# A change to a kernel

A Trainium2 kernel in Tile. Each change is traced through the code before it is run; then its result is given, and at the end why.

## The inputs

From the reference program:

~~~python
kernel_name = 'mk_pixart_seq_d4_seqx_r8_29a4b3'
~~~

The reference program's inputs, by name, type and shape:

~~~text
x: float32 [128, 64, 128]
ctx_1024: float32 [128, 64, 128]
cond_1024: float32 [128, 128]
L0_xcond_Wq: float32 [128, 128]
L0_xcond_bq: float32 [128]
L0_xcond_Wkv: float32 [128, 256]
L0_xcond_bkv: float32 [256]
L0_xcond_Wp: float32 [128, 128]
L0_xcond_bp: float32 [128]
L0_xcond_Wss_q: float32 [128, 256]
L0_xcond_bss_q: float32 [256]
L0_xcond_Wss_kv: float32 [128, 256]
L0_xcond_bss_kv: float32 [256]
L1_xcond_W_mod: float32 [128, 768]
L1_xcond_b_mod: float32 [768]
L1_xcond_W_qkv: float32 [128, 384]
L1_xcond_b_qkv: float32 [384]
L1_xcond_W_proj: float32 [128, 128]
L1_xcond_b_proj: float32 [128]
L1_xcond_W_qc: float32 [128, 128]
L1_xcond_b_qc: float32 [128]
L1_xcond_W_kvc: float32 [128, 256]
L1_xcond_b_kvc: float32 [256]
L1_xcond_W_cproj: float32 [128, 128]
L1_xcond_b_cproj: float32 [128]
L1_xcond_W_mlp1: float32 [128, 512]
L1_xcond_b_mlp1: float32 [512]
L1_xcond_W_mlp2: float32 [512, 128]
L1_xcond_b_mlp2: float32 [128]
L2_xcond_w_ada: float32 [128, 1152]
L2_xcond_b_ada: float32 [1152]
L2_xcond_w_qkv: float32 [128, 384]
L2_xcond_b_qkv: float32 [384]
L2_xcond_w_so: float32 [128, 128]
L2_xcond_b_so: float32 [128]
L2_xcond_w_q: float32 [128, 128]
L2_xcond_b_q: float32 [128]
L2_xcond_w_kv: float32 [128, 256]
L2_xcond_b_kv: float32 [256]
L2_xcond_w_co: float32 [128, 128]
L2_xcond_b_co: float32 [128]
L2_xcond_w_m1: float32 [128, 1024]
L2_xcond_b_m1: float32 [1024]
L2_xcond_w_m2: float32 [512, 128]
L2_xcond_b_m2: float32 [128]
L3_xcond_adaln_w: float32 [128, 768]
L3_xcond_adaln_b: float32 [768]
L3_xcond_qkv_w: float32 [128, 384]
L3_xcond_qkv_b: float32 [384]
L3_xcond_sa_proj_w: float32 [128, 128]
L3_xcond_sa_proj_b: float32 [128]
L3_xcond_q_w: float32 [128, 128]
L3_xcond_q_b: float32 [128]
L3_xcond_kv_w: float32 [128, 256]
L3_xcond_kv_b: float32 [256]
L3_xcond_ca_proj_w: float32 [128, 128]
L3_xcond_ca_proj_b: float32 [128]
L3_xcond_fc1_w: float32 [128, 512]
L3_xcond_fc1_b: float32 [512]
L3_xcond_fc2_w: float32 [512, 128]
L3_xcond_fc2_b: float32 [128]
~~~

## The kernel

This version passes the check below. Parts that the changes do not touch are left out, as marked.

~~~python
import math
import random
from contextlib import ExitStack
import concourse.bass as bass
import concourse.tile as tile
from concourse import mybir
from concourse.masks import make_identity
from concourse._compat import with_exitstack
F32 = mybir.dt.float32
AF = mybir.ActivationFunctionType
ALU = mybir.AluOpType
AX = mybir.AxisListType
P = 128
B, S, D = 128, 64, 128
NH, HD = 16, 8
NG = 4
CB = 8
T = CB * S
NCHUNK = B // CB
NT = T // P
NPAIR = CB // 2
N_ATTN = 7
TOPK = 16
MLP = 512
LANES = 8
NJ = MLP // P
TRIES = 48
NSOME = 30
NQBD, NPROB, NVAL = 3, 8, 4
SCALE = 1.0 / math.sqrt(HD)
REC_HI, REC_LO = 2.0**64, 2.0**-100
GONE = -(2.0**126)
BIASES = [
    ("L0_xcond_bss_q", 2), ("L0_xcond_bss_kv", 2), ("L1_xcond_b_mod", 6),
    ("L2_xcond_b_ada", 9), ("L3_xcond_adaln_b", 6),
    ("L0_xcond_bq", 1), ("L0_xcond_bkv", 2), ("L0_xcond_bp", 1),
    ("L1_xcond_b_qkv", 3), ("L1_xcond_b_proj", 1), ("L1_xcond_b_qc", 1),
    ("L1_xcond_b_kvc", 2), ("L1_xcond_b_cproj", 1), ("L1_xcond_b_mlp1", 4), ("L1_xcond_b_mlp2", 1),
    ("L2_xcond_b_qkv", 3), ("L2_xcond_b_so", 1), ("L2_xcond_b_q", 1),
    ("L2_xcond_b_kv", 2), ("L2_xcond_b_co", 1), ("L2_xcond_b_m1", 8), ("L2_xcond_b_m2", 1),
    ("L3_xcond_qkv_b", 3), ("L3_xcond_sa_proj_b", 1), ("L3_xcond_q_b", 1),
    ("L3_xcond_kv_b", 2), ("L3_xcond_ca_proj_b", 1), ("L3_xcond_fc1_b", 4), ("L3_xcond_fc2_b", 1),
]
NBIAS = sum(n for _, n in BIASES)
CONDS = [
    ("L0q", "L0_xcond_Wss_q", "L0_xcond_bss_q", "scale shift"),
    ("L0kv", "L0_xcond_Wss_kv", "L0_xcond_bss_kv", "scale shift"),
    ("L1", "L1_xcond_W_mod", "L1_xcond_b_mod", "shift scale gate shift scale gate"),
    ("L2", "L2_xcond_w_ada", "L2_xcond_b_ada", "shift scale gate shift scale gate shift scale half"),
    ("L3", "L3_xcond_adaln_w", "L3_xcond_adaln_b", "shift scale gate shift scale gate"),
]
WEIGHTS = [
# ... lines 53 to 63 left out
MIXED = {
# ... lines 65 to 68 left out
PLAIN = [
# ... lines 70 to 73 left out
GATES = [
# ... lines 75 to 82 left out
PE, DVE, ACT, POOL, SP = "PE", "DVE", "ACT", "POOL", "SP"
class Planned:
    def __init__(self, make, kind, turn):
        self.make, self.kind, self.turn = make, kind, turn
        self.real, self.writer, self.readers, self.ops, self.end = None, None, [], [], 0.0
        self.taken = False
    def __call__(self):
        if self.real is None:
            self.real = self.make()
        return self.real
class Operation:
    def __init__(self, engine, cost, latency, tiles, needs, give, bulk, table, small, within):
        self.engine, self.cost, self.latency = engine, cost, latency
        self.tiles, self.needs, self.give, self.bulk = tiles, needs, give, bulk
        self.table, self.small, self.within = table, small, within
        self.end, self.after = None, []
        self.missing = sum(d.end is None for d in needs)
        self.ready = 0.0
        for d in needs:
            d.after.append(self)
            if d.end is not None:
                self.ready = max(self.ready, d.end + (Plan.HOP if d.engine != engine else 0.0))
class Plan:
    SPARE = 4
    HOP = 150.0
    SWITCH = 1300.0
    IDLE = 1000.0
    SHAPE = 95.0
    BLOCK = 256
    FETCH = 3400.0
    def __init__(self, tc, slots, warm, seed):
        self.tc, self.last, self.warm, self.random = tc, {}, warm, random.Random(seed)
        self.size = slots
        self.free = {kind: [(0.0, k) for k in range(n)] for kind, n in slots.items()}
        self.made, self.next_turn = {}, {}
        self.engine_free = dict.fromkeys((PE, DVE, ACT, POOL, SP), 0.0)
        self.ops = None
        self.table = None
        self.small, self.blocks = 0, [(k, -self.FETCH) for k in range(0, self.BLOCK, 32)]
    def tile(self, make, kind, bufs=None):
        if kind not in self.free:
            self.free[kind] = [(0.0, k) for k in range(bufs)]
        turn = None
        if bufs is not None:
            turn = self.made.get(kind, 0)
            self.made[kind] = turn + 1
        return Planned(make, kind, turn)
    def kept(self, real):
        t = Planned(None, None, None)
        t.real, t.taken = real, True
        return t
    def op(self, engine, cost, outs, ins, give, latency=0.0, bulk=False, table=None, small=0, within=False):
        tiles = list(dict.fromkeys([*outs, *ins]))
        needs = {}
        for t in tiles:
            if t.writer is not None:
                needs[t.writer] = True
        for t in outs:
            needs.update(dict.fromkeys(t.readers))
        o = Operation(engine, cost * self.random.uniform(0.99, 1.01), latency, tiles, needs, give, bulk, table, small, within)
        for t in outs:
            t.writer, t.readers = o, []
        for t in ins:
            if t not in outs:
                t.readers.append(o)
        for t in tiles:
            t.ops.append(o)
        self.ops.append(o)
    def start(self, o, first=True):
        at = self.engine_free[o.engine]
# ... lines 153 to 156 left out
        at = max(at, o.ready)
# ... lines 158 to 169 left out
                if len(self.free[kind]) < len(tiles) + (0 if first or kind != "some" else self.SPARE):
# ... lines 171 to 180 left out
        return at
    def late(self, o, at, keep=False):
        total = 0.0
        for k, (used, asked) in enumerate(self.blocks):
            waits, n = 0.0, o.small
            while used + n >= self.BLOCK:
                n -= self.BLOCK - used
                there = at + waits + o.cost * (1 - n / o.small)
                waits += max(0.0, asked + self.FETCH - there)
                used, asked = 0, max(there, asked + self.FETCH)
# ... lines 191 to 194 left out
    PSUM = ("mm", "ps", "po")
    def led(self, p, seen, want):
        if p.end is not None or p in seen:
            return True
        if not all(self.led(d, seen, want) for d in p.needs):
            return False
        seen.add(p)
        for t in p.tiles:
            if not t.taken and t not in want.setdefault(t.kind, []):
                want[t.kind].append(t)
        return True
    def give_out(self, o, at):
        idle, fresh = at - self.engine_free[o.engine], None
        for t in [t for tiles in o.want.values() for t in tiles]:
# ... lines 209 to 237 left out
    def in_turn(self, give):
        traced = self.tc.nc.cur_bb.bb.instructions
        n = len(traced)
        give()
        behind = mybir.DependencyInfo(mybir.DependencyClass.NoSync, mybir.DependencyReason.DATA)
        for i in self.tc.nc.cur_bb.bb.instructions[n:]:
            if i.engine in self.last:
                self.tc.add_manual_dep(i, self.last[i.engine], behind, reason="in turn")
            self.last[i.engine] = i.name
    WINDOW, AHEAD = 80, 40
    def run(self, lanes, count, ahead=()):
        todo = [[] for _ in lanes] + [[(-1, o) for o in ahead]]
        chunk = 0
        while True:
            for n, write in enumerate(lanes):
                if len(todo[n]) <= self.AHEAD and chunk < count:
                    self.ops = []
                    write(chunk)
                    todo[n] += [(chunk, o) for o in self.ops]
                    chunk += 1
            best = None
            oldest = min((ops[0][0] for ops in todo[: len(lanes)] if ops), default=None)
            for n, ops in enumerate(todo):
                for i, (c, o) in enumerate(ops[: self.WINDOW]):
                    if o.missing or best and max(o.ready, self.engine_free[o.engine]) > best[0][0]:
                        continue
                    at = self.start(o, c == oldest or o.within)
                    if at is not None and (best is None or (at, o.bulk, c >= 0, i, c) < best[0]):
                        best = (at, o.bulk, c >= 0, i, c), n, i, o
            if best is None:
                return math.inf if any(todo) else max(self.engine_free.values())
            (at, *_), n, i, o = best
            del todo[n][i]
            self.give_out(o, at)
@with_exitstack
def kernel_body(ctx: ExitStack, tc: tile.TileContext, ins: dict, out: bass.AP, nchunk: int = NCHUNK):
    nc = tc.nc
    const = ctx.enter_context(tc.tile_pool(name="const", bufs=1))
    ps_mm = ctx.enter_context(tc.tile_pool(name="ps_mm", bufs=3, space=bass.MemoryType.PSUM))
    ps_s = ctx.enter_context(tc.tile_pool(name="ps_s", bufs=2, space=bass.MemoryType.PSUM))
    ps_o = ctx.enter_context(tc.tile_pool(name="ps_o", bufs=1, space=bass.MemoryType.PSUM))
    def mm_tile(name):
        return ps_mm.tile([P, T], F32, tag="mm", name=name)
    def mixed(to, of):
        nc.vector.tensor_copy(
            to.rearrange("p (g d h) -> p g h d", g=NG, h=4), of.rearrange("p (g h d) -> p g h d", g=NG, h=4)
        )
    ident = const.tile([P, P], F32, name="ident")
    make_identity(nc, ident)
    ones = const.tile([P, P], F32, name="ones")
    nc.gpsimd.memset(ones, 1.0)
    minus_half = const.tile([P, NT], F32, name="minus_half")
    nc.gpsimd.memset(minus_half, -0.5)
    cond_in = const.tile([P, D], F32, name="cond_in")
    bias_in = const.tile([NBIAS, P], F32, name="bias_in")
    bias = const.tile([P, NBIAS], F32, name="bias")
    mixed_bias = const.tile([P, NBIAS], F32, name="mixed_bias")
    bm1h = const.tile([P, NJ], F32, name="bm1h")
    scT = const.tile([P, B], F32, name="scT")
    dram = ctx.enter_context(tc.tile_pool(name="dram", bufs=1, space=bass.MemoryType.DRAM))
    gates_dram = [dram.tile([B, 2, D], F32, name=f"gates{n}") for n in range(len(GATES))]
    mods, W, plain, col, at = {}, {}, {}, {}, 0
    for name, n in BIASES:
        col[name] = at
        at += n
    for key, _, _, kinds in CONDS:
        for i, kind in enumerate(kinds.split()):
            if kind in ("scale", "shift"):
                mods[key, i] = const.tile([P, B], F32, name=f"mod_{key}_{i}")
    for name, k, n in WEIGHTS:
        W[name] = const.tile([P, n] if k == 1 else [P, k, n], F32, name=f"w_{name}")
    for name, *_ in PLAIN:
        plain[name] = const.tile([P, D], F32, name=f"plain_{name}")
    def bvec(name, i=0):
        return bias[:, col[name] + i : col[name] + i + 1]
    def bmix(name):
        return mixed_bias[:, col[name] : col[name] + 1]
    def prepare(plan, ready, all_of_it, vblocks, queries, pool):
        plan.ops = []
        op = plan.op
        def clear(kind, cost, give):
            t = plan.tile(lambda: None, kind)
            op(POOL, cost, [t], [], lambda: give(t.slot))
            return t
        def clear_values(k):
            nc.gpsimd.memset(vblocks[k], 0.0)
            for b in range(2):
                nc.gpsimd.memset(vblocks[k][b * S : (b + 1) * S, :, :, b, HD : HD + 1], 1.0)
        cleared = [clear("qbd", 1800, lambda k: nc.gpsimd.memset(queries[k], 0.0)) for _ in range(plan.size["qbd"])]
        cleared += [clear("values", 1500, clear_values) for _ in range(plan.size["values"])]
        if not all_of_it:
            op(SP, 1, ready, cleared, lambda: None)
            return plan.ops
        def scratch(width):
            t = plan.tile(lambda: pool[t.slot][:, :width], "some")
            return t
        def mm(name):
            return plan.tile(lambda: mm_tile(name), "mm")
        ci, bi, th, mb, ph, biases = plan.kept(True), plan.kept(True), scratch(D), scratch(P), mm("ph"), plan.kept(True)
        op(SP, 500, [ci], [], lambda: nc.sync.dma_start(out=cond_in, in_=ins["cond_1024"]), 2000)
        op(SP, 500, [bi], [], lambda: nc.sync.dma_start(out=bias_in, in_=ins["biases"]), 2000)
        op(DVE, 290, [mb], [bi], lambda: mixed(mb()[:NBIAS], bias_in))
        def turn_biases():
            nc.tensor.transpose(ph()[:, :NBIAS], bias_in, ident[:NBIAS, :NBIAS])
            nc.tensor.transpose(ph()[:, P : P + NBIAS], mb()[:NBIAS], ident[:NBIAS, :NBIAS])
        def keep_biases():
            nc.vector.tensor_copy(bias, ph()[:, :NBIAS])
            nc.vector.tensor_copy(mixed_bias, ph()[:, P : P + NBIAS])
            at = col["L2_xcond_b_m1"]
            nc.vector.tensor_scalar(bm1h, bias[:, at : at + NJ], 0.5, None, ALU.mult)
        op(PE, 400, [ph], [bi, mb], turn_biases)
        op(DVE, 600, [biases], [ph], keep_biases)
        pc = mm("pc")
        op(ACT, 320, [th], [ci], lambda: nc.scalar.activation(th(), cond_in, AF.Tanh, scale=0.5))
        def silu():
            nc.vector.scalar_tensor_tensor(th(), th(), 1.0, cond_in, ALU.add, ALU.mult)
            nc.vector.tensor_scalar_mul(th(), th(), 0.5)
        op(DVE, 520, [th], [th, ci], silu)
        op(PE, 220, [pc], [th], lambda: nc.tensor.transpose(pc()[:, :P], th(), ident))
        sc = plan.kept(True)
        op(DVE, 290, [sc], [pc], lambda: nc.vector.tensor_copy(scT, pc()[:, :P]))
        def spread_bias(p, bname, i, start):
            r = col[bname] + i
            nc.tensor.matmul(p, lhsT=ident[:NBIAS, r : r + 1].to_broadcast([NBIAS, P]), rhs=bias_in, start=start, stop=True)
        def added(p, w, b, bv):
            if w is not None:
                nc.tensor.matmul(p, lhsT=bvec(*bv).to_broadcast([P, P]), rhs=W[w], start=True, stop=False)
            spread_bias(p, b, 0, w is None)
        for layer in range(4):
# ... lines 367 to 381 left out
                    def products(p=p, cw=cw, those=those):
                        for i, _ in those:
                            nc.tensor.matmul(
                                p()[:, i * P : (i + 1) * P], lhsT=cw()[:, i * P : (i + 1) * P], rhs=scT, start=True, stop=True
                            )
                    def keep(p=p, those=those, key=key, i0=i0, bname=bname):
                        for i, kind in those:
                            b, one = bvec(bname, i0 + i), (1.0, ALU.add) if kind == "scale" else (None,)
                            nc.vector.tensor_scalar(mods[key, i0 + i], p()[:, i * P : (i + 1) * P], b, one[0], ALU.add, *one[1:])
# ... lines 391 to 407 left out
                    def order(raw=raw, name=name, m=m):
                        for i in range(0, m, P):
                            mixed(W[name][:, i : i + P], raw()[:, i : i + P])
# ... lines 411 to 419 left out
            for name, w, b, bv in PLAIN:
                if name.startswith(of):
                    p, done = mm("pb"), plan.kept(True)
                    op(PE, 450, [p], [ready_w[w], bi, biases], lambda p=p, w=w, b=b, bv=bv: added(p()[:, :D], w, b, bv), bulk=late)
                    op(ACT, 300, [done], [p], lambda p=p, name=name: nc.scalar.copy(plain[name], p()[:, :D]), bulk=late)
                    parts.append(done)
            for n, (key, i, w, b, bv) in enumerate(GATES):
                if key != of:
                    continue
                bname, kinds = next((bname, kinds.split()) for k, _, bname, kinds in CONDS if k == key)
                cw, g, p, done = weights[key, i - i % 4], scratch(2 * D), mm("pg"), plan.kept(True)
                def products(cw=cw, i=i, p=p, bname=bname, w=w, b=b, bv=bv):
                    nc.tensor.matmul(
                        p()[:, :D], lhsT=scT, rhs=cw()[:, i % 4 * P : (i % 4 + 1) * P], start=True, stop=False
                    )
                    spread_bias(p()[:, :D], bname, i, False)
                    added(p()[:, D : 2 * D], w, b, bv)
                def keep(g=g, p=p, half=kinds[i] == "half"):
                    nc.vector.tensor_copy(g()[:, :D], p()[:, :D])
                    nc.vector.tensor_tensor(g()[:, D:], g()[:, :D], p()[:, D : 2 * D], ALU.mult)
                    if half:
                        nc.vector.tensor_scalar_mul(g()[:, :D], g()[:, :D], 0.5)
                op(PE, 900, [p], [cw, sc, bi, biases, *([ready_w[w]] if w else [])], products, bulk=late)
                op(DVE, 600, [g], [p], keep, bulk=late)
                op(SP, 400, [done], [g], lambda n=n, g=g: nc.sync.dma_start(
                    out=gates_dram[n].rearrange("b k d -> b (k d)"), in_=g()
                ), 2500, bulk=late)
                parts.append(done)
            op(SP, 1, [ready[layer]], parts, lambda: None)
        return plan.ops
    x_flat = ins["x"].rearrange("b s d -> (b s) d")
    c_flat = ins["ctx_1024"].rearrange("b s d -> (b s) d")
    o_flat = out.rearrange("b s d -> (b s) d")
    def by_batch(m, c):
        return m[:, c * CB : (c + 1) * CB].unsqueeze(2).to_broadcast([P, CB, S])
    def b3(t):
        return t.rearrange("p (b s) -> p b s", b=CB)
    HW = HD + 1
    def lane(n, plan, work, safe, acc, ready, vblocks, queries, pool):
        op, layer = plan.op, [0]
        def wop(engine, cost, outs, takes, *rest, **how):
            op(engine, cost, outs, [*takes, ready[layer[0]]], *rest, **how)
        def sb(shape, tag, bufs=1):
            name = f"{tag}{n}"
            return plan.tile(lambda: work.tile(shape, F32, tag=name, name=name, bufs=bufs), name, bufs)
        def mm(name):
            return plan.tile(lambda: mm_tile(name), "mm")
        def shared(shape, tag):
            return plan.tile(lambda: work.tile(shape, F32, tag=tag, name=tag, bufs=plan.size[tag]), tag)
        def some(shape):
            def make():
                a = pool[t.slot]
                return a.rearrange("p (a b) -> p a b", a=shape[1]) if len(shape) == 3 else (
                    a.rearrange("p (a b c) -> p a b c", a=shape[1], b=shape[2]) if len(shape) == 4 else a
                )
            t = plan.tile(make, "some")
            return t
        if not safe:
            sums = [plan.kept(a) for a in acc]
        def load(src, c, tag=None, behind=()):
            t = sb([P, NT, D], "x") if tag == "x" else some([P, NT, D])
            op(SP, 900, [t], behind, lambda: nc.sync.dma_start(
                out=t(), in_=src[c * T : (c + 1) * T, :].rearrange("(t p) d -> p t d", p=P)
            ), 4000)
            return t
        def flip(x, name):
            p = mm(name)
            def turn():
                for t in range(NT):
                    nc.tensor.transpose(p()[:, t * P : (t + 1) * P], x()[:, t, :], ident)
            op(PE, 460, [p], [x], turn)
            return p
        def moments(x):
            parts = sb([P, NT, 3], "parts")
            def stats():
                for t in range(0, NT, 2):
                    nc.vector.bn_stats(
                        parts()[:, t : t + 2, :].rearrange("p t k -> p (t k)"),
                        x()[:, t : t + 2, :].rearrange("p t d -> p d t"),
                    )
            op(DVE, 740, [parts], [x], stats)
            return parts
# ... lines 502 to 508 left out
            def norm():
                for t in range(NT):
                    nc.vector.tensor_scalar(
                        xn()[:, t, :], x()[:, t, :], mv()[:, t, 1:2], rstd()[:, t : t + 1], ALU.subtract, ALU.mult
                    )
            op(DVE, 1480, [xn], [x, mv, rstd], norm)
            return flip(xn, "pn")
        def modulate(h, pn, scale, shift, c):
            wop(DVE, 690, [h], [pn], lambda: nc.vector.tensor_tensor(b3(h()), b3(pn()), by_batch(scale, c), ALU.mult))
            op(POOL, 1080, [h], [h], lambda: nc.gpsimd.tensor_tensor(b3(h()), b3(h()), by_batch(shift, c), ALU.add))
        def ln(x, eps, scale=None, shift=None, c=None):
            mv = moments(x)
            pn = normal(x, mv, eps)
            h = some([P, T])
            if scale is None:
                op(ACT, 585, [h], [pn], lambda: nc.scalar.copy(h(), pn()))
            else:
                modulate(h, pn, scale, shift, c)
            return h, mv
        def attention(hq, hkv, wq, bq, wk, wv, topk=False):
            taken = plan.kept(True)
            pk = mm("pk")
            wop(PE, 865, [pk], [hkv], lambda: nc.tensor.matmul(pk(), lhsT=wk, rhs=hkv(), start=True, stop=True))
            kT = some([P, T])
            op(ACT, 585, [kT], [pk], lambda: nc.scalar.copy(kT(), pk()))
            pq, qbd = mm("pq"), plan.tile(lambda: queries[qbd.slot], "qbd")
            wop(PE, 865, [pq, qbd, taken], [hq], lambda: nc.tensor.matmul(pq(), lhsT=wq, rhs=hq(), start=True, stop=True))
            qT = some([P, T])
            op(ACT, 590, [qT, qbd], [pq], lambda: nc.scalar.activation(qT(), pq(), AF.Identity, bias=bq))
            def spread():
                for j in range(4):
                    nc.sync.dma_start(out=qbd()[j::4, j, :], in_=qT()[j::4, :])
            op(SP, 2900, [qbd], [qT], spread, 2500)
            pv = mm("pv")
            vbuf = plan.tile(lambda: vblocks[vbuf.slot], "values")
            def values():
                for m in range(NPAIR):
                    cols = slice(m * P, (m + 1) * P)
                    nc.tensor.matmul(pv()[:, cols], lhsT=hkv()[:, cols], rhs=wv, start=True, stop=True)
            wop(PE, 900, [pv, vbuf], [hkv, taken], values)
            def keep():
                for b in range(2):
                    rows = slice(b * S, (b + 1) * S)
                    nc.scalar.copy(
                        vbuf()[rows, :, :, b, 0:HD],
                        pv()[rows].rearrange("p (m h d) -> p m h d", m=NPAIR, d=HD),
                    )
            op(ACT, 1200, [vbuf], [pv], keep)
            on = some([P, 2, 2, D])
            recs = sb([P, 2, NH, 2], "rec", 2)
            if topk and not safe:
                counts = sb([P, 8], "counts")
            def probs():
                return [shared([P, 2, 2, 4, S], "prob") for _ in range(2)]
            def weigh(quad):
                pscs = [plan.tile(lambda: ps_s.tile([P, 2, 2, 4 * S], F32, tag="ps", name="ps"), "ps") for _ in range(2)]
                def scores():
                    for u in range(2):
                        for b in range(2):
                            for g in range(NG):
                                bb = quad * 4 + u * 2 + b
                                rows, cols = slice(32 * g, 32 * g + 32), slice(bb * S, (bb + 1) * S)
                                nc.tensor.matmul(
                                    pscs[g // 2]()[b * S : (b + 1) * S, g % 2, u].rearrange("p (h q) -> p h q", h=4),
                                    lhsT=kT()[rows, cols],
                                    rhs=qbd()[rows, :, cols],
                                    start=True,
                                    stop=True,
                                )
                prs = probs()
                op(PE, 1050, [*pscs, *prs, taken], [kT, qbd], scores, small=64)
                for psc, pr in zip(pscs, prs):
                    op(ACT, 1020, [pr], [psc], lambda pr=pr, psc=psc: nc.scalar.activation(
                        pr().rearrange("p g u h q -> p (g u h q)"), psc().rearrange("p g u c -> p (g u c)"),
                        AF.Exp, scale=SCALE,
                    ), table="exp")
                return prs
            def weigh_rows(i, prs):
                quad, gp = divmod(i, 2)
                psc = plan.tile(lambda: ps_s.tile([P, 2, 2, 2, 2, S], F32, tag="ps", name="ps"), "ps")
                def scores():
                    for u in range(2):
                        for k in range(2):
                            for b in range(2):
                                for e in range(2):
                                    for gi in range(2):
                                        g, bb = 2 * gp + gi, quad * 4 + u * 2 + b
                                        rows, cols = slice(32 * g, 32 * g + 32), slice(bb * S, (bb + 1) * S)
# ... lines 597 to 606 left out
                for half in range(2):
                    ex = some([P, 8, S])
                    def s8(half=half):
                        return psc().rearrange("p g u k b s -> p (g u k b) s")[:, 8 * half : 8 * half + 8]
                    if topk:
# ... lines 612 to 619 left out
                if topk:
                    ws = []
                    for half, ex in enumerate(exs):
# ... lines 623 to 625 left out
                            def take(ex=ex, w=w, m1=m1, m2=m2, j0=j0):
                                rows = range(j0, j0 + 2)
                                for j in rows:
                                    nc.vector.max(m1()[:, j, :], ex()[:, j, :])
                                for j in rows:
                                    nc.vector.match_replace(w()[:, j, :], m1()[:, j, :], ex()[:, j, :], GONE)
                                for j in rows:
                                    nc.vector.max(m2()[:, j, :], w()[:, j, :])
                                for j in rows if safe else ():
                                    nc.vector.match_replace(w()[:, j, :], m2()[:, j, :], w()[:, j, :], GONE)
                            op(DVE, 1320 if safe else 890, [m1, m2, w], [ex], take, bulk=True, within=True)
                        if safe:
                            op(POOL, 1080, [ex], [ex, m1], lambda ex=ex, m1=m1: nc.gpsimd.tensor_tensor(
                                ex(), ex(), m1()[:, :, 0:1].to_broadcast([P, 8, S]), ALU.subtract
                            ))
                        else:
                            op(DVE, 808, [w, counts], [ex, m2], lambda ex=ex, m2=m2, w=w, k=2 * i + half: (
                                nc.vector.scalar_tensor_tensor(
                                    w(), ex(), 1.0, m2()[:, :, 7:8].to_broadcast([P, 8, S]), ALU.mult, ALU.is_ge,
                                    accum_out=counts()[:, k : k + 1],
                                )
                            ))
                        ws.append(w)
                for half, ex in enumerate(exs):
                    op(ACT, 630, [ex], [ex], lambda ex=ex: nc.scalar.activation(ex(), ex(), AF.Exp, scale=SCALE), table="exp")
                    if topk:
                        w = ws[half]
                        if safe:
                            op(DVE, 690, [ex], [ex, w], lambda ex=ex, w=w: nc.vector.scalar_tensor_tensor(
                                ex(), w(), GONE, ex(), ALU.is_equal, ALU.mult
                            ))
                        else:
                            op(POOL, 1310, [ex], [ex, w], lambda ex=ex, w=w: nc.gpsimd.tensor_tensor(
                                ex(), ex(), w(), ALU.mult
                            ))
                for half, ex in enumerate(exs):
                    ppt = mm("ppt")
                    def turn(ppt=ppt, ex=ex):
                        for k in range(4):
                            nc.tensor.transpose(
                                ppt()[:, k * P : (k + 1) * P],
                                ex()[:, 2 * k : 2 * k + 2, :].rearrange("p b s -> p (b s)"), ident,
                            )
                    op(PE, 460, [ppt], [ex], turn)
                    def back(ppt=ppt, half=half):
                        pr8 = pr().rearrange("p g u (k e) q -> p (g u k) (e q)", e=2)
                        nc.scalar.copy(pr8[:, 4 * half : 4 * half + 4], ppt().rearrange("p (k q) -> p k q", k=4))
                    op(ACT, 600, [pr], [ppt], back)
            def gather(quad, prs):
                po = plan.tile(lambda: ps_o.tile([P, NH, 2, HW], F32, tag="po", name="po"), "po")
                def weighted():
                    for gp in range(2):
                        for gi in range(2):
                            for j in range(4):
                                for part in range(4):
                                    u, half = divmod(part, 2)
                                    h = 4 * (2 * gp + gi) + j
                                    nc.tensor.matmul(
                                        po()[32 * part : 32 * part + 32, h].rearrange("p b w -> p (b w)"),
                                        lhsT=prs[gp]()[:, gi, u, j, 32 * half : 32 * half + 32],
                                        rhs=vbuf()[:, 2 * quad + u, h].rearrange("p b w -> p (b w)"),
                                        start=True,
                                        stop=True,
                                    )
                op(PE, 1202, [po], [*prs, vbuf], weighted, small=256, within=True)
                op(DVE, 350, [recs], [po], lambda: nc.vector.reciprocal(
                    recs()[:, quad].unsqueeze(3), po()[:, :, :, HD : HD + 1]
                ))
                op(DVE, 420, [on], [po, recs], lambda: nc.vector.tensor_tensor(
                    on()[:, quad].rearrange("p b (h d) -> p h b d", d=HD),
                    po()[:, :, :, 0:HD],
                    recs()[:, quad].unsqueeze(3).to_broadcast([P, NH, 2, HD]),
                    ALU.mult,
                ))
            for quad in range(2):
                if topk or safe:
                    prs = probs()
                    for gp in range(2):
                        weigh_rows(2 * quad + gp, prs)
                else:
                    prs = weigh(quad)
                gather(quad, prs)
            if not safe:
                def watch():
                    r = recs().rearrange("p v h b -> p (v h b)")
                    nc.gpsimd.tensor_scalar(fits, r, REC_LO, None, ALU.is_ge)
                    nc.gpsimd.tensor_tensor(acc[0], acc[0], r, ALU.add)
                    nc.gpsimd.tensor_tensor(acc[1], acc[1], fits, ALU.add)
                op(POOL, 1080, sums[:2], [recs], watch)
                if topk:
                    op(POOL, 320, [sums[2]], [counts], lambda: nc.gpsimd.tensor_tensor(
                        acc[2], acc[2], counts(), ALU.add
                    ))
            pot = mm("pot")
            def turn():
                pot5 = pot().rearrange("p (v u b q) -> p v b u q", v=2, u=2, b=2)
                for quad in range(2):
                    for b in range(2):
                        nc.tensor.transpose(pot5[:, quad, b], on()[:, quad, b, :], ident)
            op(PE, 460, [pot], [on], turn)
            oT, oT.behind = some([P, T]), recs
            op(ACT, 585, [oT], [pot], lambda: nc.scalar.copy(oT(), pot()))
            return oT
        def by_token(n, part, c, behind):
            g = some([P, NT, D])
            def fetch():
                for e in range(2):
                    rows = gates_dram[n][c * CB + e : (c + 1) * CB : 2, part, :]
                    nc.sync.dma_start(
                        out=g()[e * S : (e + 1) * S], in_=rows.unsqueeze(0).to_broadcast([S, NT, D])
                    )
            wop(SP, 1300, [g], behind, fetch, 2500)
            return g
        def add(x, gate, c, parts):
            if isinstance(gate, str):
                wop(POOL, 1310, [x], [x], lambda: nc.gpsimd.tensor_tensor(
                    x(), x(), plain[gate].unsqueeze(1).to_broadcast([P, NT, D]), ALU.add
                ), bulk=True)
            else:
                g = by_token(gate, 1, c, [parts])
                op(POOL, 1310, [x], [x, g], lambda: nc.gpsimd.tensor_tensor(x(), x(), g(), ALU.add), bulk=True)
        def residual(py, x, gate, c, behind):
            if isinstance(gate, str):
                op(DVE, 690, [x], [x, py], lambda: nc.vector.tensor_tensor(x(), v3(py()), x(), ALU.add))
            else:
                g = by_token(gate, 0, c, [behind])
                y = some([P, NT, D])
                op(DVE, 690, [y], [py, g], lambda: nc.vector.tensor_tensor(y(), v3(py()), g(), ALU.mult))
                op(POOL, 1310, [x], [x, y], lambda: nc.gpsimd.tensor_tensor(x(), x(), y(), ALU.add))
        def v3(p):
            return p.rearrange("p (t d) -> p t d", t=NT)
        def project(oT, w, x, gate, c):
            py = mm("py")
            def product():
                for t in range(NT):
                    cols = slice(t * P, (t + 1) * P)
                    nc.tensor.matmul(py()[:, cols], lhsT=oT()[:, cols], rhs=w, start=True, stop=True)
            wop(PE, 900, [py], [oT], product)
            residual(py, x, gate, c, oT.behind)
        def mlp_out(gs, w2, x, gate, c):
            py = mm("py")
            def sum_up():
                for t in range(NT):
                    cols = slice(t * P, (t + 1) * P)
                    for j in range(NJ):
                        nc.tensor.matmul(
                            py()[:, cols], lhsT=gs[j // 2]()[:, j % 2, cols], rhs=w2[:, j, :], start=(j == 0), stop=(j == NJ - 1)
                        )
            wop(PE, 3570, [py], gs, sum_up)
            residual(py, x, gate, c, gs[1])
        def product(w, j, h, name, *takes):
            p = mm(name)
            wop(PE, 865, [p, *takes], [h], lambda: nc.tensor.matmul(
                p(), lhsT=w[:, j * P : (j + 1) * P], rhs=h(), start=True, stop=True
            ))
            return p
        def gelu_mlp(h, w1, b1, w2, x, gate, c):
            gs = [shared([P, NJ // 2, T], "prob") for _ in range(2)]
            def part(j):
                ph = product(w1, j, h, "ph", *([] if j else gs))
                op(ACT, 690, [gs[j // 2]], [ph], lambda: nc.scalar.activation(
                    gs[j // 2]()[:, j % 2, :], ph(), AF.Gelu_apprx_tanh, bias=bvec(b1, j)
                ), table="gelu")
            for j in range(NJ):
                part(j)
            mlp_out(gs, w2, x, gate, c)
        def swiglu_mlp(h, w1, b1, w2, x, gate, c):
            gs = [shared([P, NJ // 2, T], "prob") for _ in range(2)]
            def part(j):
                pa = product(w1, j, h, "pa", *([] if j else gs))
                z, w = some([P, T]), some([P, T])
                op(ACT, 690, [z], [pa], lambda: nc.scalar.activation(z(), pa(), AF.Identity, bias=bvec(b1, j)))
                op(ACT, 690, [w], [pa], lambda: nc.scalar.activation(
                    w(), pa(), AF.Tanh, bias=bm1h[:, j : j + 1], scale=0.5
                ))
                op(DVE, 740, [z], [w, z], lambda: nc.vector.scalar_tensor_tensor(z(), w(), 1.0, z(), ALU.add, ALU.mult))
                pg = product(w1, NJ + j, h, "pg")
                op(DVE, 740, [gs[j // 2]], [pg, z], lambda: nc.vector.scalar_tensor_tensor(
                    gs[j // 2]()[:, j % 2, :], pg(), bvec(b1, NJ + j), z(), ALU.add, ALU.mult
                ))
# ... lines 806 to 808 left out
        def chunk(c):
            def qkv(w, b):
                w = W[w]
                return w[:, 0:D], bmix(b), w[:, D : 2 * D], w[:, 2 * D : 3 * D]
            def q_kv(wq, bq, wkv):
                w = W[wkv]
                return W[wq], bmix(bq), w[:, 0:D], w[:, D : 2 * D]
            x = load(x_flat, c, "x")
            def scaled(key, scale, shift):
                return mods[key, scale], mods[key, shift], c
            def context(behind, eps=None, *scaled):
                ct, ck = load(c_flat, c, behind=behind), some([P, T])
                pn = flip(ct, "pc") if eps is None else normal(ct, moments(ct), eps)
                if scaled:
                    modulate(ck, pn, *scaled)
                else:
                    op(ACT, 585, [ck], [pn], lambda: nc.scalar.copy(ck(), pn()))
                return ck
# ... lines 827 to 851 left out
            h, mv = ln(x, 1e-6, *scaled("L2", 4, 3))
            add(x, 3, c, mv)
            o = attention(
                h, ck, *q_kv("L2_xcond_w_q", "L2_xcond_b_q", "L2_xcond_w_kv"), topk=True
            )
            project(o, W["L2_xcond_w_co"], x, 3, c)
            h, mv = ln(x, 1e-6, *scaled("L2", 7, 6))
            add(x, 4, c, mv)
            swiglu_mlp(h, W["L2_xcond_w_m1"], "L2_xcond_b_m1", W["L2_xcond_w_m2"], x, 4, c)
            layer[0] = 3
            h, mv = ln(x, 1e-6, *scaled("L3", 1, 0))
            add(x, 5, c, mv)
            o = attention(h, h, *qkv("L3_xcond_qkv_w", "L3_xcond_qkv_b"))
            project(o, W["L3_xcond_sa_proj_w"], x, 5, c)
            ck = context([o.behind])
            h, mv = ln(x, 1e-6)
            add(x, "L3c", c, mv)
            o = attention(h, ck, *q_kv("L3_xcond_q_w", "L3_xcond_q_b", "L3_xcond_kv_w"))
            project(o, W["L3_xcond_ca_proj_w"], x, "L3c", c)
            h, mv = ln(x, 1e-6, *scaled("L3", 4, 3))
            add(x, 6, c, mv)
            gelu_mlp(h, W["L3_xcond_fc1_w"], "L3_xcond_fc1_b", W["L3_xcond_fc2_w"], x, 6, c)
            op(SP, 100, [], [x], lambda: nc.sync.dma_start(
                out=o_flat[c * T : (c + 1) * T, :].rearrange("(t p) d -> p t d", p=P), in_=x()
            ), 4000)
        return chunk
    def network(lanes, safe, acc=None):
        def warm(tile, ns):
            axes = " ".join("abcde"[: len(tile.shape) - 1])
            flat = tile.rearrange(f"p {axes} -> p ({axes})")
            columns = int(ns / 1.7)
            while columns > 0:
                n = min(columns, flat.shape[1], 512)
                nc.tensor.matmul(flat[:, :n], lhsT=ident, rhs=ident[:, 0:1].to_broadcast([P, n]), start=True, stop=True)
                columns -= n
        slots = {"mm": 3, "ps": 2, "po": 1, "qbd": 1 if safe else NQBD, "prob": 2 if safe else NPROB,
                 "values": 1 if safe else NVAL, "some": 10 if safe else NSOME}
        def planned(seed, tc=None, work=None, *tiles):
            plan = Plan(tc, slots, warm, seed)
            tiles, ready = tiles or (None, None, None), [plan.kept(True) for _ in range(4)]
            ahead = prepare(plan, ready, not safe, *tiles)
            return plan.run([lane(n, plan, work, safe, acc, ready, *tiles) for n in range(min(lanes, nchunk))], nchunk, ahead)
        seed = 0 if safe else min(range(TRIES), key=planned)
        with tc.tile_pool(name=f"work{int(safe)}", bufs=1) as work:
            vblocks = []
            for k in range(slots["values"]):
                v = work.tile([P, NPAIR, NH, 2, HW], F32, tag=f"vbuf{k}", name=f"vbuf{k}", bufs=1)
                vblocks.append(v)
            queries = []
            for k in range(slots["qbd"]):
                q = work.tile([P, 4, T], F32, tag=f"qbd{k}", name=f"qbd{k}", bufs=1)
                queries.append(q)
            pool = [work.tile([P, T], F32, tag=f"some{k}", name=f"some{k}", bufs=1) for k in range(slots["some"])]
            assert planned(seed, tc, work, vblocks, queries, pool) < math.inf
    acc = [const.tile([P, m], F32, name=k) for k, m in (("recsum", 4 * NH), ("fitting", 4 * NH), ("taken", 8))]
    fits = const.tile([P, 4 * NH], F32, name="fits")
    for a in acc:
        nc.gpsimd.memset(a, 0.0)
    network(LANES, False, acc)
    ok = const.tile([P, 8 * NH + 8], F32, name="ok")
    nc.vector.tensor_scalar(ok[:, 0 : 4 * NH], acc[0], REC_HI, None, ALU.is_le)
    nc.vector.tensor_scalar(ok[:, 4 * NH : 8 * NH], acc[1], float(N_ATTN * nchunk), None, ALU.is_equal)
    nc.vector.tensor_scalar(ok[:, 8 * NH :], acc[2], float(8 * TOPK * nchunk), None, ALU.is_equal)
    ok1 = const.tile([P, 1], F32, name="ok1")
    nc.vector.tensor_reduce(ok1, ok, AX.X, ALU.min)
    pok = mm_tile("pok")
    nc.tensor.matmul(pok[0:1, 0:1], lhsT=ok1, rhs=ones[:, 0:1], start=True, stop=True)
    n_ok = const.tile([1, 1], mybir.dt.int32, name="n_ok")
    nc.vector.tensor_copy(n_ok, pok[0:1, 0:1])
# ... lines 921 to 923 left out
def kernel(**inputs):
# ... lines 925 to 934 left out
    for name, a in host.items():
        a = _np.ascontiguousarray(a)
        arrays[f"in_{name}_dram"] = a
        args[name] = nc.dram_tensor(
            f"in_{name}_dram", a.shape, _mybir.dt.from_np(a.dtype), kind="ExternalInput"
        ).ap()
    out = nc.dram_tensor("out_0_dram", (B, S, D), F32, kind="ExternalOutput").ap()
# ... lines 942 to 946 left out
~~~

## The check

Each version is built for the chip and then run in the instruction-level simulator with its race detector on. The run must end, and the outputs must be finite and agree with the reference within bounds. A version can fail by a data race, a semaphore race, a deadlock, NaN or inf, wrong values, a read of memory that it has not written, or a refusal by the build. The simulator fills memory that was never written with NaN and refuses most reads of bytes that still belong to an earlier tile. Tile gives a tile its slot at its first write; tiles of one tag take their slots in the order in which the code first writes them, while other ready work may be reordered; a deadlock over slots is found when the kernel is built. The race detector takes semaphore waits and drains, with what follows from them, as order. Queue order serves between TensorE's matmuls and transposes, except in the row-tile case below; on another engine it does not order a compute instruction's write after an earlier compute instruction's read, whatever the distance. It also counts as data races, when nothing orders them, two engines on one PSUM bank and 32-partition quadrant, reads included; two matmuls from different row tiles of one tiling mode into one bank and quadrant; and two Pool instructions in which different Q7 cores both read or both write the same 16 partitions, the cores being counted from each operand's start partition. A wait on an engine's compute instruction covers its earlier compute instructions. Most reads of SBUF or PSUM bytes last written under another tensor's name are refused, padding included.

## Change 1, to the kernel above

~~~diff
--- before.py
+++ after.py
@@ -24,7 +24,7 @@
 MLP = 512
 LANES = 8
 NJ = MLP // P
-TRIES = 48
+TRIES = 2
 NSOME = 30
 NQBD, NPROB, NVAL = 3, 8, 4
 SCALE = 1.0 / math.sqrt(HD)
@@ -312,7 +312,10 @@
         return bias[:, col[name] + i : col[name] + i + 1]
     def bmix(name):
         return mixed_bias[:, col[name] : col[name] + 1]
-    def prepare(plan, ready, all_of_it, vblocks, queries, pool):
+    VW = 2 * HD + 2
+    def v4(v):
+        return v[:, : NPAIR * NH * VW].rearrange("p (m h w) -> p m h w", m=NPAIR, h=NH)
+    def prepare(plan, ready, all_of_it, vblocks, queries, pool, spills):
         plan.ops = []
         op = plan.op
         def clear(kind, cost, give):
@@ -322,7 +325,7 @@
         def clear_values(k):
             nc.gpsimd.memset(vblocks[k], 0.0)
             for b in range(2):
-                nc.gpsimd.memset(vblocks[k][b * S : (b + 1) * S, :, :, b, HD : HD + 1], 1.0)
+                nc.gpsimd.memset(v4(vblocks[k])[b * S : (b + 1) * S, :, :, 2 * HD + b : 2 * HD + b + 1], 1.0)
         cleared = [clear("qbd", 1800, lambda k: nc.gpsimd.memset(queries[k], 0.0)) for _ in range(plan.size["qbd"])]
         cleared += [clear("values", 1500, clear_values) for _ in range(plan.size["values"])]
         if not all_of_it:
@@ -454,8 +457,7 @@
         return m[:, c * CB : (c + 1) * CB].unsqueeze(2).to_broadcast([P, CB, S])
     def b3(t):
         return t.rearrange("p (b s) -> p b s", b=CB)
-    HW = HD + 1
-    def lane(n, plan, work, safe, acc, ready, vblocks, queries, pool):
+    def lane(n, plan, work, safe, acc, ready, vblocks, queries, pool, spills):
         op, layer = plan.op, [0]
         def wop(engine, cost, outs, takes, *rest, **how):
             op(engine, cost, outs, [*takes, ready[layer[0]]], *rest, **how)
@@ -550,12 +552,12 @@
                 for b in range(2):
                     rows = slice(b * S, (b + 1) * S)
                     nc.scalar.copy(
-                        vbuf()[rows, :, :, b, 0:HD],
+                        v4(vbuf())[rows, :, :, 0 : 2 * HD].rearrange("p m h (d b) -> p m h d b", b=2)[:, :, :, :, b],
                         pv()[rows].rearrange("p (m h d) -> p m h d", m=NPAIR, d=HD),
                     )
             op(ACT, 1200, [vbuf], [pv], keep)
-            on = some([P, 2, 2, D])
-            recs = sb([P, 2, NH, 2], "rec", 2)
+            recs = sb([P, T // HD], "rec", 2)
+            spill = plan.tile(lambda: spills[spill.slot], "spill")
             if topk and not safe:
                 counts = sb([P, 8], "counts")
             def probs():
@@ -672,31 +674,28 @@
                         nc.scalar.copy(pr8[:, 4 * half : 4 * half + 4], ppt().rearrange("p (k q) -> p k q", k=4))
                     op(ACT, 600, [pr], [ppt], back)
             def gather(quad, prs):
-                po = plan.tile(lambda: ps_o.tile([P, NH, 2, HW], F32, tag="po", name="po"), "po")
+                po = plan.tile(lambda: ps_o.tile([P, NG, 2, S], F32, tag="po", name="po"), "po")
                 def weighted():
                     for gp in range(2):
                         for gi in range(2):
-                            for j in range(4):
-                                for part in range(4):
-                                    u, half = divmod(part, 2)
-                                    h = 4 * (2 * gp + gi) + j
+                            for u in range(2):
+                                for j in range(4):
+                                    g = 2 * gp + gi
+                                    at = ((2 * quad + u) * NH + 4 * g + j) * VW
                                     nc.tensor.matmul(
-                                        po()[32 * part : 32 * part + 32, h].rearrange("p b w -> p (b w)"),
-                                        lhsT=prs[gp]()[:, gi, u, j, 32 * half : 32 * half + 32],
-                                        rhs=vbuf()[:, 2 * quad + u, h].rearrange("p b w -> p (b w)"),
+                                        po()[32 * j : 32 * j + 32, g, u],
+                                        lhsT=vbuf()[:, at : at + 32],
+                                        rhs=prs[gp]()[:, gi, u, j],
                                         start=True,
                                         stop=True,
                                     )
-                op(PE, 1202, [po], [*prs, vbuf], weighted, small=256, within=True)
-                op(DVE, 350, [recs], [po], lambda: nc.vector.reciprocal(
-                    recs()[:, quad].unsqueeze(3), po()[:, :, :, HD : HD + 1]
-                ))
-                op(DVE, 420, [on], [po, recs], lambda: nc.vector.tensor_tensor(
-                    on()[:, quad].rearrange("p b (h d) -> p h b d", d=HD),
-                    po()[:, :, :, 0:HD],
-                    recs()[:, quad].unsqueeze(3).to_broadcast([P, NH, 2, HD]),
-                    ALU.mult,
-                ))
+                op(PE, 1000, [po], [*prs, vbuf], weighted, small=128, within=True)
+                pe = some([P, T])
+                op(ACT, 585, [pe], [po], lambda: nc.scalar.copy(pe(), po().rearrange("p g u q -> p (g u q)")))
+                op(SP, 500, [parts[quad]], [pe, spill], lambda: nc.sync.dma_start(
+                    out=spill()[0][:, :, quad].rearrange("g p e -> p g e"), in_=pe().rearrange("p (g e) -> p g e", g=NG)
+                ), 2500)
+            parts = [plan.kept(True), plan.kept(True)]
             for quad in range(2):
                 if topk or safe:
                     prs = probs()
@@ -705,26 +704,45 @@
                 else:
                     prs = weigh(quad)
                 gather(quad, prs)
+            cs = sb([P, T // HD], "sums")
+            def by_head():
+                return spill()[0].rearrange("g (j r) v e -> (g j) (r v e)", r=32)
+            op(SP, 450, [cs], [spill, *parts], lambda: nc.sync.dma_start(
+                out=cs(), in_=by_head()[:, HD * T : (HD + 1) * T].rearrange("h (c k) -> h c k", k=S)
+            ), 2200)
+            oS = some([P, T])
+            op(SP, 450, [oS], [spill, *parts], lambda: nc.sync.dma_start(
+                out=oS(), in_=by_head()[:, : HD * T].rearrange("h (d t) -> h d t", t=T)
+            ), 2500)
+            op(DVE, 650, [recs], [cs], lambda: nc.vector.reciprocal(recs(), cs()))
+            back = plan.kept(True)
+            op(SP, 450, [back], [spill, recs], lambda: nc.sync.dma_start(
+                out=spill()[1].rearrange("h (c k) -> (h c) k", k=S), in_=recs()
+            ), 2200)
+            rb = some([P, T])
+            op(SP, 450, [rb], [spill, back], lambda: nc.sync.dma_start(
+                out=rb(), in_=spill()[1].unsqueeze(1).to_broadcast([NH, HD, T])
+            ), 2500)
+            def scaled():
+                nc.gpsimd.tensor_tensor(
+                    oT().rearrange("p (t b q) -> p b t q", b=2, q=S),
+                    oS().rearrange("p (b t q) -> p b t q", b=2, q=S),
+                    rb().rearrange("p (b t q) -> p b t q", b=2, q=S),
+                    ALU.mult,
+                )
+            oT = some([P, T])
+            op(POOL, 1290, [oT], [oS, rb], scaled)
+            oT.behind = recs
             if not safe:
                 def watch():
-                    r = recs().rearrange("p v h b -> p (v h b)")
-                    nc.gpsimd.tensor_scalar(fits, r, REC_LO, None, ALU.is_ge)
-                    nc.gpsimd.tensor_tensor(acc[0], acc[0], r, ALU.add)
+                    nc.gpsimd.tensor_scalar(fits, recs(), REC_LO, None, ALU.is_ge)
+                    nc.gpsimd.tensor_tensor(acc[0], acc[0], recs(), ALU.add)
                     nc.gpsimd.tensor_tensor(acc[1], acc[1], fits, ALU.add)
                 op(POOL, 1080, sums[:2], [recs], watch)
                 if topk:
                     op(POOL, 320, [sums[2]], [counts], lambda: nc.gpsimd.tensor_tensor(
                         acc[2], acc[2], counts(), ALU.add
                     ))
-            pot = mm("pot")
-            def turn():
-                pot5 = pot().rearrange("p (v u b q) -> p v b u q", v=2, u=2, b=2)
-                for quad in range(2):
-                    for b in range(2):
-                        nc.tensor.transpose(pot5[:, quad, b], on()[:, quad, b, :], ident)
-            op(PE, 460, [pot], [on], turn)
-            oT, oT.behind = some([P, T]), recs
-            op(ACT, 585, [oT], [pot], lambda: nc.scalar.copy(oT(), pot()))
             return oT
         def by_token(n, part, c, behind):
             g = some([P, NT, D])
@@ -885,24 +903,31 @@
                 nc.tensor.matmul(flat[:, :n], lhsT=ident, rhs=ident[:, 0:1].to_broadcast([P, n]), start=True, stop=True)
                 columns -= n
         slots = {"mm": 3, "ps": 2, "po": 1, "qbd": 1 if safe else NQBD, "prob": 2 if safe else NPROB,
-                 "values": 1 if safe else NVAL, "some": 10 if safe else NSOME}
+                 "values": 1 if safe else NVAL, "some": 10 if safe else NSOME, "spill": 1 if safe else LANES}
         def planned(seed, tc=None, work=None, *tiles):
             plan = Plan(tc, slots, warm, seed)
-            tiles, ready = tiles or (None, None, None), [plan.kept(True) for _ in range(4)]
+            tiles, ready = tiles or (None,) * 4, [plan.kept(True) for _ in range(4)]
             ahead = prepare(plan, ready, not safe, *tiles)
             return plan.run([lane(n, plan, work, safe, acc, ready, *tiles) for n in range(min(lanes, nchunk))], nchunk, ahead)
         seed = 0 if safe else min(range(TRIES), key=planned)
         with tc.tile_pool(name=f"work{int(safe)}", bufs=1) as work:
             vblocks = []
             for k in range(slots["values"]):
-                v = work.tile([P, NPAIR, NH, 2, HW], F32, tag=f"vbuf{k}", name=f"vbuf{k}", bufs=1)
+                v = work.tile([P, NPAIR * NH * VW + 32 - VW], F32, tag=f"vbuf{k}", name=f"vbuf{k}", bufs=1)
                 vblocks.append(v)
             queries = []
             for k in range(slots["qbd"]):
                 q = work.tile([P, 4, T], F32, tag=f"qbd{k}", name=f"qbd{k}", bufs=1)
                 queries.append(q)
             pool = [work.tile([P, T], F32, tag=f"some{k}", name=f"some{k}", bufs=1) for k in range(slots["some"])]
-            assert planned(seed, tc, work, vblocks, queries, pool) < math.inf
+            spills = [
+                (
+                    dram.tile([NG, P, 2, P], F32, name=f"spill{int(safe)}_{k}"),
+                    dram.tile([NH, T], F32, name=f"spillrec{int(safe)}_{k}"),
+                )
+                for k in range(slots["spill"])
+            ]
+            assert planned(seed, tc, work, vblocks, queries, pool, spills) < math.inf
     acc = [const.tile([P, m], F32, name=k) for k, m in (("recsum", 4 * NH), ("fitting", 4 * NH), ("taken", 8))]
     fits = const.tile([P, 4 * NH], F32, name="fits")
     for a in acc:
~~~

### Trace

1. The diff, hunk by hunk.
- `TRIES` 48 → 2: fewer planner seeds.
- New `VW` = 18 and `v4`; `prepare` and `lane` take `spills`; `HW` is removed.
- `clear_values`: the ones move to column `2 * HD + b` of each head block.
- `keep`: values go to column 2d+b.
- `on` is removed; `recs` becomes [128, 64]; new planner kind `spill`.
- `gather`: `po` becomes [128, 4, 2, 64] with operands swapped; ACT copies it to `pe`; a DMA writes `spill()[0]`.
- New tail: DMAs into `cs` (tag `sums{n}`) and `oS`, the reciprocal, a round trip through `spill()[1]` into `rb`, a Pool product into `oT`.
- `watch` reads `recs()` flat; `pot`, its transposes and its copy are removed.
- `slots["spill"]` is 8 (1 if safe); `vbuf` is [128, 1166]; the DRAM tiles are [4, 128, 2, 128] and [16, 512].

2. Does `lhsT=vbuf()[:, at : at + 32]` leave the tile? `at = ((2 * quad + u) * NH + 4 * g + j) * VW` is 0 on the first trip, 18 at j=1, and (16+4+2)·18 = 396 at quad 0, u=1, g=1, j=2. On the last trip it is 63·18 = 1134, ending at 1166. The width is 1152 + 32 − 18 = 1166, so the last window ends on the last column. `nc.gpsimd.memset(vblocks[k], 0.0)` writes all 1166 columns under that name first.

3. Contents of a head block. `keep` writes partitions b·64 to b·64+63 at columns 2d+b, with steps 288, 18 and 2 over three free dims. Columns of the other parity keep the memset zero on those partitions. Column 16+b holds 1.0 on batch b's partitions only, and `keep` stops at `0 : 2 * HD`. The zero memset and the ones memset at partition 64 overlap on different Q7 cores; this is a write after write on one tile, for which Tile emits the semaphore.

4. The matmul. `rhs=prs[gp]()[:, gi, u, j]` is [128, 64], with (b, key) on partitions. Output row r of quadrant j is the sum over partitions of column at+r times the probability.
- r = 2d+b gives batch b's unnormalised output.
- r = 16+b gives batch b's denominator.
- r = 18 to 31 come from the next head's values or the zero pad, and are finite.

K is 128, so there is a single row tile. The outputs start at 0, 32, 64 and 96, the column positions that the Trainium skill's page "TensorE: Matmul & The Clock Gate" allows.

5. PSUM. `po` takes 4·2·64·4 = 2048 B, one bank; 3 (`mm`) + 4 (`ps`) + 1 = 8 banks. Every matmul has `start=True, stop=True`, so cleared written-bits lose no partial sum. The 32 matmuls cover 4 quadrants × 8 column blocks, so `nc.scalar.copy(pe(), ...)` reads only written bytes. ACT is now the sole reader; both DVE reads are gone. The removed `pot` block takes with it only waits on `on` and `pot`.

6. Spill layout. `pe` is (p, g, e = u·64+q) and lands at spill[g, p, quad, e]. In `by_head`, g steps 32768 = 4·8192 and j steps 8192, so (g j) merges to h = 4g+j. The column is r·256 + v·128 + u·64 + q.
- `[:, : HD * T]` is 0 to 4095, rows 0 to 15. With r = 2d+b the column is d·512 + (b·256 + v·128 + u·64 + q). `oS` therefore has partition 8h+d and column (b, 2v+u, q).
- `[:, 4096 : 4608]` is rows 16 and 17 in the same order. `cs` has partition 8h+c and 64 columns.

Both quads write all of `spill()[0]` before these reads. Rows 18 to 31 are never read back.

7. Reciprocals and token order. `recs` goes to `spill()[1]` as (h c) k, which restores column c·64+k per head. `rb` repeats that row over the 8 values of d. A repeated source is permitted by the Trainium skill's page "DMA: Bandwidth & Descriptors", and the destination names each element once. `scaled` writes element (b, t, q) to column t·128 + b·64 + q. That is batch 2t+b = quad·4 + u·2 + b, equal to `bb` in `scores`. Batch 5 (quad 1, u 0, b 1) is read at 256+128 = 384 and written at 2·128+64 = 320 = 5·64. Partition 8h+d matches the `(h d)` order that `project` contracts over.

8. `watch`. `recs()` has T // HD = 64 columns, and `acc[0]`, `acc[1]` and `fits` have 4·NH = 64. One add per attention keeps `N_ATTN * nchunk` correct. All Pool operands here and in `scaled` are in SBUF and start at partition 0, so each core keeps its own 16 partitions.

9. Are the DRAM round trips ordered? The same DMA page warns that sharing a queue does not order a read after a write; only the completion semaphore does. The spills are `dram.tile(...)` tiles of the pool `dram`, so Tile records these dependencies and emits the waits:
- read after write: spill write → `cs` and `oS` loads, and the `back` write → `rb` load;
- write after read, when a slot is reused.

The planner entries `parts` and `back` put each write ahead of its read in issue order, so these edges point backwards.

10. DMA shapes. Three loads pair an SBUF side [128, n] with a DRAM side [16, 8, n], for n = 64, 512 and 512. The element counts agree (8192, 65536, 65536), the last dims are equal and contiguous, and the SBUF pattern takes partitions from dim 0 alone. The DMA page picks the engine count from both slowest dims (128 and 16 give 16). Whether the builder accepts unequal ranks here, the Trainium skill does not say; the printed lines break no stated rule.

11. Slots. `start`, `give_out` and `late` are partly left out. A `spill` is last read by the `rb` load, which precedes `oT`. The lane's next attention depends on `oT` through `x`, and its next chunk needs the single `x{n}` slot. That gives one live spill per lane: 8 slots for 8 lanes, and 1 in the safe plan, whose call is left out. The tail holds `oS`, `rb` and `oT` together, out of 30 `some` tiles (10 if safe), while `kT`, `qT` and `pe` are finished and `on` no longer exists. `cs` has `bufs=1`, and its reader precedes the next write. A stuck plan would trip `assert planned(...) < math.inf`, and two seeds leave fewer alternatives, but no cycle shows.

12. SBUF grows by 4·56 B plus 8·256 B, about 2.3 KB. With `WEIGHTS` left out the total cannot be formed.

13. Weighing. Indices, bounds, first writes and banks all close, and no certain fault was found. Two possible stops remain, both at build time: the unequal-rank DMAs, then the planner's assert. The riskiest new access is the read `by_head()[:, : HD * T]` after the two spill writes. It is closed by `dram.tile([NG, P, 2, P], ...)`, which makes it a tracked tile, together with `[spill, *parts]` in the plan. The version is expected to pass.

Verdict before the run: it passes the check (chance of passing: 66 in 100).

### Result

The version passed the check.

## Why change 1 passed

A near version read memory that it had not written, or went out of bounds:

~~~text
RuntimeError: Attempt to read data for psum tensor po_549 (id: 26) accessed memory that's partially uninitialized
~~~

From that version to this one:

~~~diff
--- before.py
+++ after.py
@@ -313,4 +313,7 @@
     def bmix(name):
         return mixed_bias[:, col[name] : col[name] + 1]
+    VW = 2 * HD + 2
+    def v4(v):
+        return v[:, : NPAIR * NH * VW].rearrange("p (m h w) -> p m h w", m=NPAIR, h=NH)
     def prepare(plan, ready, all_of_it, vblocks, queries, pool, spills):
         plan.ops = []
@@ -323,5 +326,5 @@
             nc.gpsimd.memset(vblocks[k], 0.0)
             for b in range(2):
-                nc.gpsimd.memset(vblocks[k][b * S : (b + 1) * S, :, :, 2 * HD + b : 2 * HD + b + 1], 1.0)
+                nc.gpsimd.memset(v4(vblocks[k])[b * S : (b + 1) * S, :, :, 2 * HD + b : 2 * HD + b + 1], 1.0)
         cleared = [clear("qbd", 1800, lambda k: nc.gpsimd.memset(queries[k], 0.0)) for _ in range(plan.size["qbd"])]
         cleared += [clear("values", 1500, clear_values) for _ in range(plan.size["values"])]
@@ -455,5 +458,4 @@
     def b3(t):
         return t.rearrange("p (b s) -> p b s", b=CB)
-    VW = 2 * HD + 2
     def lane(n, plan, work, safe, acc, ready, vblocks, queries, pool, spills):
         op, layer = plan.op, [0]
@@ -551,5 +553,5 @@
                     rows = slice(b * S, (b + 1) * S)
                     nc.scalar.copy(
-                        vbuf()[rows, :, :, 0 : 2 * HD].rearrange("p m h (d b) -> p m h d b", b=2)[:, :, :, :, b],
+                        v4(vbuf())[rows, :, :, 0 : 2 * HD].rearrange("p m h (d b) -> p m h d b", b=2)[:, :, :, :, b],
                         pv()[rows].rearrange("p (m h d) -> p m h d", m=NPAIR, d=HD),
                     )
@@ -680,7 +682,8 @@
                                 for j in range(4):
                                     g = 2 * gp + gi
+                                    at = ((2 * quad + u) * NH + 4 * g + j) * VW
                                     nc.tensor.matmul(
-                                        po()[32 * j : 32 * j + VW, g, u],
-                                        lhsT=vbuf()[:, 2 * quad + u, 4 * g + j],
+                                        po()[32 * j : 32 * j + 32, g, u],
+                                        lhsT=vbuf()[:, at : at + 32],
                                         rhs=prs[gp]()[:, gi, u, j],
                                         start=True,
@@ -911,5 +914,5 @@
             vblocks = []
             for k in range(slots["values"]):
-                v = work.tile([P, NPAIR, NH, VW], F32, tag=f"vbuf{k}", name=f"vbuf{k}", bufs=1)
+                v = work.tile([P, NPAIR * NH * VW + 32 - VW], F32, tag=f"vbuf{k}", name=f"vbuf{k}", bufs=1)
                 vblocks.append(v)
             queries = []
~~~

The version holds because everything that reads `po` finds written bytes. The new `nc.scalar.copy(pe(), po().rearrange("p g u q -> p (g u q)"))` reads all 128 partitions × 512 columns, although a head needs only `VW` = 18 rows of its 32-partition quadrant. The rule comes from the check and its message: a copy's read of memory never written is refused.

The near version wrote `po()[32 * j : 32 * j + VW, g, u]`, leaving 14 partitions per quadrant unwritten, 56 of 128. The message, "psum tensor po_549 ... partially uninitialized", does not name the reader, but this copy is the only instruction in `gather` that reads `po`, and the diff leaves it unchanged. The original kernel read `po` across all partitions too, protected by `po()[32 * part : 32 * part + 32, h]`.

This version writes `po()[32 * j : 32 * j + 32, g, u]` from `lhsT=vbuf()[:, at : at + 32]`, so 32 matmuls fill 4 quadrants × 8 blocks of 64 columns. The last window starts at 63·18 = 1134 and ends at 1166, the width `NPAIR * NH * VW + 32 - VW`. `nc.gpsimd.memset(vblocks[k], 0.0)` writes the 14 pad columns. The loads from `by_head()` stop at column 4608, row 17, so the extra rows never reach an output; the near version's stale rows would likely have been dropped on a chip as well (not run).

The trace in hindsight. Steps 2 and 5 decided it: the 32-column window stays inside the 1166-column tile, and the matmuls cover all of `po` before the copy. Step 13 ranked the `by_head()` read as the riskiest access, whereas the near version broke on the coverage of `po`, which step 5 had closed.

The result settles both open doubts for this build: the [128, n] against [16, 8, n] DMAs of step 10 are accepted, and the planner's assert holds with two seeds. Step 11 rested on the partly left-out `start` and `give_out`, and step 12 could not form the total without `WEIGHTS`. The chip was not run.

To carry over. When a change evacuates a whole PSUM tile with one copy, count the partitions and columns that the matmuls write against those the copy reads. If the `lhsT` window is widened to fill a quadrant, check that the last window ends inside the tile and that its pad columns are written first.
